# A change to a kernel

A Trainium2 kernel in raw Bass. Each change is traced through the code before it is run; then its result is given, and at the end why.

## The inputs

The reference program's inputs, by name, type and shape:

~~~text
L0_attn_x: float32 [16, 256, 128]
L0_attn_Wq: float32 [128, 128]
L0_attn_Wk: float32 [128, 128]
L0_attn_Wv: float32 [128, 128]
L0_attn_Wbeta: float32 [128, 4]
L0_attn_Wo: float32 [128, 128]
L0_attn_g_norm: float32 [32]
L0_ffn_W_r: float32 [128, 128]
L0_ffn_W_k: float32 [128, 128]
L0_ffn_W_v: float32 [128, 128]
L0_ffn_mu_r: float32 [128]
L0_ffn_mu_k: float32 [128]
L1_attn_Wq: float32 [8, 16, 128, 64]
L1_attn_bq: float32 [8, 16, 64]
L1_attn_Wk: float32 [8, 16, 128, 64]
L1_attn_bk: float32 [8, 16, 64]
L1_attn_Wv: float32 [8, 16, 128, 64]
L1_attn_bv: float32 [8, 16, 64]
L1_attn_Wo: float32 [8, 1024, 128]
L1_attn_bo: float32 [8, 128]
L1_attn_ln1_s: float32 [8, 128]
L1_attn_ln1_b: float32 [8, 128]
L1_attn_W1: float32 [8, 128, 512]
L1_attn_b1: float32 [8, 512]
L1_attn_W2: float32 [8, 512, 128]
L1_attn_b2: float32 [8, 128]
L1_attn_ln2_s: float32 [8, 128]
L1_attn_ln2_b: float32 [8, 128]
L1_ffn_weight: float32 [128, 128]
L1_ffn_ln_gamma: float32 [128]
L1_ffn_ln_beta: float32 [128]
L2_attn_Wq: float32 [128, 128]
L2_attn_bq: float32 [128]
L2_attn_Wk: float32 [128, 128]
L2_attn_bk: float32 [128]
L2_attn_Wv: float32 [128, 128]
L2_attn_bv: float32 [128]
L2_ffn_wi_w: float32 [512, 128]
L2_ffn_wo_w: float32 [128, 512]
L2_ffn_lora_As: float32 [8, 16, 128]
L2_ffn_lora_Bs: float32 [8, 512, 16]
L2_ffn_top_k_indices: int32 [2]
L2_ffn_top_k_values: float32 [2]
L3_attn_Wq: float32 [128, 128]
L3_attn_bq: float32 [128]
L3_attn_Wk: float32 [128, 128]
L3_attn_bk: float32 [128]
L3_attn_Wv: float32 [128, 128]
L3_attn_bv: float32 [128]
L3_attn_Wpos: float32 [128, 128]
L3_attn_Wout: float32 [128, 128]
L3_attn_bout: float32 [128]
L3_attn_u_bias: float32 [16, 8]
L3_attn_v_bias: float32 [16, 8]
L3_attn_ln_gamma: float32 [128]
L3_attn_ln_beta: float32 [128]
L3_ffn_w_gate: float32 [352, 128]
L3_ffn_w_up: float32 [352, 128]
L3_ffn_w_down: float32 [128, 352]
~~~

## The kernel

This version passes the check below. Parts that the changes do not touch are left out, as marked.

~~~python
import math
from contextlib import ExitStack
import concourse.bass as bass
import numpy as np
from concourse import mybir
F32 = mybir.dt.float32
I32 = mybir.dt.int32
BF16 = mybir.dt.bfloat16
ALU = mybir.AluOpType
ACT = mybir.ActivationFunctionType
AX = mybir.AxisListType
P = 128
B, T, D = 16, 256, 128
QT = 4
GT = QT * P
G = B * T // GT
NQ = GT // T
TQ = T // P
# ... lines 19 to 60 left out
class Ev:
    def __init__(self, sem, per=1, credit=0, base=0):
        self.sem, self.per, self.credit, self.base = sem, per, credit, base
    def wait(self, eng, t, k=None):
        eng.wait_ge(self.sem, t * self.per + ((self.per if k is None else k) + self.credit + self.base))
    def wait_free(self, eng, t, k=None):
        eng.wait_ge(self.sem, t * self.per + ((self.per if k is None else k) + self.base))
    def ended(self, groups):
        return self.base + self.credit + groups * self.per
    def grant(self, eng):
        eng.sem_inc(self.sem, self.credit)
class Step:
    def __init__(self, ev, at):
# ... lines 74 to 89 stand in the diff
            if low <= s - lag < high:
                fn(s - lag, (s - lag) % 2)
    opening()
    for layer in range(layers):
        parts = parts_of(layer)
        for s in range(G):
            if s < len(hooks):
                hooks[s](layer)
            slot(parts, s, -G if layer else 0, G)
    for s in range(G, G + 3):
        slot(parts, s, 0, G)
STAGES = ("ffn0", "attn0", "ffn0", "ffn1", "attn1", "ffn1", "ffn2", "attn2", "ffn2", "ffn3", "attn3", "ffn3")
def macaron(nc, A, out, stages=STAGES):
    ctx = ExitStack()
    with ctx:
# ... lines 105 to 109 left out
        evs, after_stage = {}, {"a0": "attn0", "f2": "ffn2"}
        def ev(name, per=1, credit=0, by=None, after=None):
            old = evs.get(after)
            if old:
                e = Ev(old.sem, per, credit, old.ended(G * stages.count(after_stage[after[:2]])) - credit)
# ... lines 115 to 121 left out
        taken = {}
        def stage_memory(stage):
# ... lines 124 to 140 left out
        stats = sb("stats", [P, 2, QT, 6])
# ... lines 142 to 163 left out
        x_written = ev("x_written", credit=2, by="vector")
        ln_stats = ev("ln_stats", per=2)
        ln_rstd = ev("ln_rstd", per=2)
        ln_applied = ev("ln_applied")
        xt_psum = ev("xt_psum", credit=2, by="tensor")
# ... lines 169 to 174 stand in the diff
                return g + n * G
            def stats_dve(g, u):
                if n:
                    x_written.wait(nc.vector, t(g) - G)
                elif isinstance(g, int) and g == 1:
                    nc.vector.wait_ge(loaded, 16)
                for q in range(QT):
                    last = nc.vector.bn_stats(stats[:, u, q, :], tile(g, q))
# ... lines 183 to 185 left out
                for q in range(QT):
                    last = nc.vector.bn_aggr(meanvar[:, u, q, :], stats[:, u, q, :])
                last.then_inc(ln_stats.sem, 1)
            def rstd_pool(g, u):
                ln_stats.wait(nc.gpsimd, t(g))
                apart(nc.gpsimd)
                nc.gpsimd.tensor_scalar(rstd[:, u, :], meanvar[:, u, :, 1], slope, offset, ALU.mult, ALU.add)\
# ... lines 193 to 196 left out
            def apply_dve(g, u):
# ... lines 198 to 209 left out
            def copy_act(g, u):
                xt_psum.wait(nc.scalar, t(g))
# ... lines 212 to 218 stand in the diff
        pos_dram = nc.dram_tensor("pos_dram", (2, 3, P, D), BF16, kind="Internal").ap()
        def gate(eng, n):
            if n:
                return lambda: x_written.wait(eng, n * G - 1)
            return None
# ... lines 224 to 231 left out
        used = set(stages)
        if "ffn0" in used:
            scratch = stage_memory("ffn0")
# ... lines 235 to 255 left out
        def ffn0(n, rep):
            stats_dve, rstd_pool, apply_dve, transpose_pe, copy_act = ln_steps(n, 1e-5)
            def rk_pe(g, u):
# ... lines 259 to 280 left out
            def v_pe(g, u):
# ... lines 282 to 287 left out
            def add_dve(g, u):
# ... lines 289 to 293 left out
                                        ALU.mult).then_inc(f0_mul.sem, 1)
# ... lines 295 to 303 stand in the diff
            w1 = load("w1", [P, P], A["L1_ffn_weight"])
# ... lines 305 to 324 left out
            def ffn1_weights_dve(dve):
                dve.wait_ge(f1_wall, 1)
                steps = [
                    lambda: nc.vector.tensor_scalar(w1s[:, 1:2], bank[:, 5, 2:3], 1.0 / (P * P), None, ALU.mult),
                    lambda: nc.vector.tensor_scalar(w1s[:, 2:3], w1s[:, 1:2], 1e-5, None, ALU.add),
                    lambda: nc.vector.reciprocal(w1s[:, 3:4], w1s[:, 2:3]),
                    lambda: nc.vector.tensor_scalar(w1q[:], w1[:], w1s[:, 3:4], MAGIC, ALU.mult, ALU.add),
# ... lines 332 to 334 left out
                for i, step in enumerate(steps):
                    step().then_inc(f1_wq, 1)
# ... lines 337 to 347 left out
        def ffn1(n, rep):
            stats_dve, rstd_pool, apply_dve, transpose_pe, _ = ln_steps(n, 1e-5, 1e-3)
# ... lines 350 to 376 left out
            def quant_dve(g, u):
# ... lines 378 to 384 left out
            def product_pe(g, u):
                s = g + rep * G
                f1_quant.wait(nc.tensor, s)
                x_written.wait_free(nc.tensor, g + n * G)
# ... lines 389 to 392 left out
            def add_dve(g, u):
                f1_psum.wait(nc.vector, g + rep * G)
                nc.vector.scalar_tensor_tensor(tiles(g), bank[:, 2 + u, :].rearrange("p (q d) -> p q d", q=QT),
                                               f1_s[:, 4:5], tiles(g), ALU.mult, ALU.add)\
                    .then_inc(x_written.sem, 1)
# ... lines 398 to 404 stand in the diff
            programs["scalar"].append(lambda e: over_groups(e, [(0, affine_act)], gate(e, n)))
        FF2, FB2, EXPERTS, RANK = 512, 4, 8, 16
        if "ffn2" in used:
            scratch = stage_memory("ffn2")
# ... lines 409 to 435 left out
            f2_relu0 = ev("f2_relu0", per=FB2)
# ... lines 437 to 462 left out
        def ffn2(n, rep):
            stats_dve, rstd_pool, apply_dve, transpose_pe, copy_act = ln_steps(n, 1e-5)
# ... lines 465 to 474 left out
            def relu_act(g, u):
                s = g + rep * G
                for f in range(FB2):
                    f2_up.wait(nc.scalar, s, f + 1)
                    nc.scalar.activation(f2_a[:, f % 2, :], bank[:, 2 + 2 * (f % 2), :], ACT.Relu)\
                        .then_inc(f2_relu0.sem, 1)
            def relu_dve(g, u):
                s = g + rep * G
                f2_psum.wait_free(nc.vector, s)
                for f in range(FB2):
# ... lines 485 to 488 left out
                    f2_relu0.wait(nc.vector, s, f + 1)
                    nc.vector.scalar_tensor_tensor(f2_h[:, u, f, :], f2_a[:, f % 2, :], topv[:, 0:1],
                                                   f2_b[:, f % 2, :], ALU.mult, ALU.add).then_inc(f2_sum.sem, 1)
            def down_pe(g, u):
                s = g + rep * G
                f2_sum.wait(nc.tensor, s)
                x_written.wait_free(nc.tensor, g + n * G)
# ... lines 496 to 501 left out
            def add_dve(g, u):
# ... lines 503 to 510 stand in the diff
            programs["scalar"].append(lambda e: over_groups(e, [(0, copy_act), (1, relu_act)], gate(e, n)))
# ... lines 512 to 514 left out
        def fp4_steps(src, dst, scale, inv, v, m, nb):
            blocks = lambda a: a.rearrange("p (n k) -> p n k", k=BLOCK)
            spread = lambda a: a.unsqueeze(2).to_broadcast([a.shape[0], nb, BLOCK])
            return [
# ... lines 519 to 525 left out
                lambda: nc.vector.tensor_tensor(v, v, m, ALU.add),
# ... lines 527 to 530 left out
        if "ffn3" in used:
            scratch = stage_memory("ffn3")
# ... lines 533 to 546 left out
            f3_nb = sb("f3_nb", [P, 2, QT])
# ... lines 548 to 557 left out
            f3_upc = scratch("f3_upc", [P, 2, QT, FF3])
            f3_xq = scratch("f3_xq", [P, 2, QT, D])
# ... lines 560 to 566 stand in the diff
            f3_xabs = ev("f3_xabs", after="f2_relu1")
            f3_habs = ev("f3_habs", after="f2_up")
# ... lines 569 to 577 left out
            def ffn3_weights_dve(dve, first, many):
                for j, (w, rows, cols) in list(enumerate(W_JOBS))[first:first + many]:
# ... lines 580 to 583 left out
                    for k, step in enumerate(steps):
                        step().then_inc(f3_wstep, 1)
                        dve.wait_ge(f3_wstep, j * FP4_STEPS + k + 1)
        def ffn3(n, rep):
            stats_dve, rstd_pool, _, _, copy_act = ln_steps(n, 1e-5)
            by_block = lambda a: a.rearrange("p (n k) -> p n k", k=BLOCK)
            spread = lambda a, nb: a.unsqueeze(2).to_broadcast([P, nb, BLOCK])
            def bias_pool(g, u):
                s = g + rep * G
                ln_rstd.wait(nc.gpsimd, g + n * G)
                nc.gpsimd.tensor_tensor(f3_nb[:, u, :], meanvar[:, u, :, 0], rstd[:, u, :], ALU.mult)\
                    .then_inc(f3_bias.sem, 1)
                f3_bias.wait(nc.gpsimd, s, 1)
                apart(nc.gpsimd)
                nc.gpsimd.tensor_scalar(f3_nb[:, u, :], f3_nb[:, u, :], -1.0, None, ALU.mult).then_inc(f3_bias.sem, 1)
            def apply_act(g, u):
                f3_bias.wait(nc.scalar, g + rep * G)
# ... lines 601 to 625 left out
            def x_round_dve(g, u):
# ... lines 627 to 643 left out
            def up_pe(qs):
                def fn(g, u):
                    s = g + rep * G
                    xt_ready.wait(nc.tensor, g + n * G)
                    if n and isinstance(g, int) and g == 0:
                        x_written.wait(nc.tensor, n * G - 1)
# ... lines 650 to 655 left out
            def silu_act(qs):
                def fn(g, u):
                    s = g + rep * G
                    if qs[0] == 0:
                        if n and isinstance(g, int) and g == 0:
                            x_written.wait(nc.scalar, n * G - 1)
# ... lines 662 to 701 left out
            def h_scale_dve(g, u):
# ... lines 703 to 708 left out
            def turn_pe(i):
                r0, rows = F3B[i]
                def fn(g, u):
# ... lines 712 to 714 left out
                    if i == 0:
                        x_written.wait(nc.tensor, g + n * G - 1)
# ... lines 717 to 723 left out
                def fn(g, u):
                    s = g + rep * G
                    if i == 0:
                        f3_psum.wait_free(nc.scalar, s)
                    f3_turned.wait(nc.scalar, s, i + 1)
                    nc.scalar.activation(f3_hT[0:rows, u, i, :], bank[0:rows, 6 + i % 2, :], ACT.Copy)\
                        .then_inc(f3_copied.sem, 1)
# ... lines 731 to 740 left out
            def add_dve(g, u):
# ... lines 742 to 750 stand in the diff
                    (2, turn_pe(2)), (2, down_pe)], gate(e, n)))
            programs["scalar"].append(lambda e: over_groups(
                e, [(2, copy_act), (2, silu_act((0, 1))), (4, copy_h_act(0)), (4, copy_h_act(1)),
                    (2, silu_act((2, 3))), (3, h_abs_act), (4, copy_h_act(2)), (1, x_abs_act), (0, apply_act)]))
        if "attn2" in used:
            scratch = stage_memory("attn2")
# ... lines 757 to 768 left out
            a2_rowr = sb("a2_rowr", [1, 2, P])
# ... lines 770 to 776 stand in the diff
            a2_sum = scratch("a2_sum", [P, 2, QT])
# ... lines 778 to 793 left out
            def rotated(dst, src):
# ... lines 795 to 797 left out
                nc.vector.tensor_tensor(b[:, :, :, 1], a[:, :, :, 1], a[:, :, :, 0], ALU.add).then_inc(a2_wstep, 1)
# ... lines 799 to 814 left out
        def attn2(n, rep):
            stats_dve, rstd_pool, _, _, _ = ln_steps(n, 1e-5)
# ... lines 817 to 820 left out
            def bias_pool(g):
# ... lines 822 to 830 left out
                nc.gpsimd.tensor_scalar(a2_nb[:, u, :], a2_nb[:, u, :], -1.0, None, ALU.mult).then_inc(a2_bias.sem, 1)
# ... lines 832 to 849 left out
            def proj_pe(g):
                u = g % 2
                xt_ready.wait(nc.tensor, g + n * G)
                if g == 0:
                    x_written.wait(nc.tensor, n * G - 1)
# ... lines 855 to 865 left out
            def rope_dve(g):
# ... lines 867 to 869 left out
                for i in range(2):
                    a2_proj.wait(nc.vector, g, i + 1)
                    nc.vector.scalar_tensor_tensor(
# ... lines 873 to 875 left out
                        ALU.add, ALU.mult).then_inc(a2_qkr.sem, 1)
            def values_dve(g):
# ... lines 878 to 880 left out
                nc.vector.tensor_tensor(a2_v[:, g % 3, :, :], bank[:, 4, :].rearrange("p (q d) -> p q d", q=QT),
                                        bv2[:].unsqueeze(1).to_broadcast([P, QT, D]), ALU.add).then_inc(a2_vr.sem, 1)
# ... lines 883 to 895 left out
                def fn(g):
                    a2_s.wait(nc.vector, g, b + 1)
                    if g >= 1:
                        a2_pr.wait(nc.vector, g - 1, b + 1)
                    nc.vector.tensor_reduce(a2_neg[:, b * TQ:(b + 1) * TQ],
                                            bank[:, 5 + b, :].rearrange("p (i t) -> p i t", i=TQ), AX.X, ALU.max,
                                            negate=True).then_inc(a2_negd.sem, 1)
# ... lines 903 to 927 left out
                def fn(g):
                    a2_t.wait(nc.scalar, g, b + 1)
                    if g >= 1:
                        a2_o.wait(nc.scalar, g - 1, b + 1)
                    nc.scalar.activation(a2_pT[:, b, :, :].rearrange("p j t -> p (j t)"), bank[:, 7, :], ACT.Copy)\
                        .then_inc(a2_tc.sem, 1)
                return fn
            def pv_pe(b):
                def fn(g):
                    a2_tc.wait(nc.tensor, g, b + 1)
                    a2_vr.wait(nc.tensor, g)
                    if b == 0:
                        x_written.wait(nc.tensor, g + n * G - 1)
# ... lines 941 to 947 left out
            def inverse_dve(g):
                a2_pr.wait(nc.vector, g)
                if g >= 2:
                    x_written.wait(nc.vector, g + n * G - 2)
                nc.vector.reciprocal(a2_inv[:, g % 2, :], a2_sum[:, g % 2, :]).then_inc(a2_invd.sem, 1)
            def add_dve(g):
                a2_o.wait(nc.vector, g)
                a2_invd.wait(nc.vector, g)
                for q in range(QT):
# ... lines 957 to 970 stand in the diff
                 (1, transpose_pe), (4, pv_pe(1))]))
# ... lines 972 to 975 left out
        if "attn0" in used:
            scratch = stage_memory("attn0")
# ... lines 978 to 1059 left out
        def attn0(n, rep):
            stats_dve, rstd_pool, apply_dve, transpose_pe, copy_act = ln_steps(n, 1e-5)
# ... lines 1062 to 1065 left out
            HEAD_ROWS = range(DK0 - 2, DK0 - 5, -1)
# ... lines 1067 to 1097 left out
            def squares_dve(g):
                a0_kept.wait(nc.vector, g)
                nc.vector.tensor_reduce(a0_rn[:], a0_sq.rearrange("p q (h k) -> p (q h) k", k=DK0),
                                        AX.X, ALU.add).then_inc(a0_ss.sem, 1)
# ... lines 1102 to 1289 left out
                def fn(g):
                    a0_p["x5"].wait(nc.scalar, g, b + 1)
                    src = first_bank(b).rearrange("p (s c) -> p s c", c=64)
                    for j in range(2):
                        last = nc.scalar.activation(a0_X5[blk(2 * j + 1), of_seq(b), blk(j)],
                                                    src[blk(2 * j), :, blk(j)], ACT.Copy)
                    last.then_inc(a0_c["x5"].sem, 1)
# ... lines 1297 to 1309 left out
                def fn(g):
                    a0_p["i21"].wait(nc.scalar, g, b + 1)
                    src = second_bank(b)[:, 0:TQ * H0 * DK0].rearrange("p (s c) -> p s c", c=DK0)
                    nc.scalar.activation(a0_I64[blk(1), of_seq(b), blk(0)], src[0:DK0, :, :], ACT.Copy, scale=-1.0)\
                        .then_inc(a0_c["i21"].sem, 1)
# ... lines 1315 to 1326 left out
                def fn(g):
                    a0_p["it5"].wait(nc.scalar, g, b + 1)
                    src = first_bank(b).rearrange("p (s c) -> p s c", c=64)
                    for j in range(2):
                        last = nc.scalar.activation(a0_It[blk(2 * j), of_seq(b), blk(2 * j + 1)],
                                                    src[blk(j), :, blk(j)], ACT.Copy, scale=-1.0)
                    last.then_inc(a0_c["it5"].sem, 1)
# ... lines 1334 to 1345 left out
                def fn(g):
                    a0_p["x6"].wait(nc.scalar, g, b + 1)
                    src = second_bank(b).rearrange("p (s c) -> p s c", c=64)
                    nc.scalar.activation(a0_X6[64:P, of_seq(b), :], src[0:64, :, :], ACT.Copy)\
                        .then_inc(a0_c["x6"].sem, 1)
                return fn
            def it6_pe(b):
                def fn(g):
                    a0_c["it5"].wait(nc.tensor, g, b + 1)
                    a0_c["x6"].wait(nc.tensor, g, b + 1)
                    for m, i in enumerate(each(b)):
                        last = nc.tensor.matmul(first_bank(b)[0:64, m * 64:(m + 1) * 64], a0_X6[:, i, :],
                                                a0_It[:, i, 64:P], start=True, stop=True)
                    last.then_inc(a0_p["it6"].sem, 1)
                return fn
            def it6_act(b):
                def fn(g):
                    a0_p["it6"].wait(nc.scalar, g, b + 1)
                    src = first_bank(b).rearrange("p (s c) -> p s c", c=64)
                    nc.scalar.activation(a0_It[0:64, of_seq(b), 64:P], src[0:64, :, :], ACT.Copy, scale=-1.0)\
                        .then_inc(a0_c["it6"].sem, 1)
# ... lines 1367 to 1382 left out
                def fn(g):
                    a0_p["e1" if c else "err"].wait(nc.scalar, g, b + 1)
                    if g >= 1 and not c:
                        a0_out.wait(nc.scalar, g - 1)
                    src = first_bank(b) if c else second_bank(b)
                    nc.scalar.activation(a0_err[:, b, c, :], src[:, 0:D], ACT.Copy)\
                        .then_inc(a0_c["e1" if c else "err"].sem, 1)
                return fn
            def state_pe(b):
                def fn(g):
                    a0_c["err"].wait(nc.tensor, g, b + 1)
                    nc.tensor.matmul(first_bank(b)[:, 0:D], a0_k[:, g % 2, b, :], a0_err[:, b, 0, :],
                                     start=True, stop=True).then_inc(a0_p["S"].sem, 1)
                return fn
            def state_act(b):
                def fn(g):
                    a0_p["S"].wait(nc.scalar, g, b + 1)
                    for h in range(H0):
                        last = nc.scalar.activation(a0_S[blk(h), b, blk(h)], first_bank(b)[blk(h), blk(h)], ACT.Copy)
                    last.then_inc(a0_c["S"].sem, 1)
                return fn
            def rest_pe(b):
                def fn(g):
                    q1 = b * TQ + 1
                    a0_c["S"].wait(nc.tensor, g, b + 1)
                    nc.tensor.matmul(second_bank(b)[:, 0:D], a0_T[:, g % 3, 2, q1 * P:(q1 + 1) * P], a0_S[:, b, :],
                                     start=True, stop=False)
                    nc.tensor.matmul(second_bank(b)[:, 0:D], NEG_IDENT, a0_vb[:, g % 2, q1, :],
                                     start=False, stop=True).then_inc(a0_p["r"].sem, 1)
                return fn
            def rest_act(b):
                def fn(g):
                    a0_p["r"].wait(nc.scalar, g, b + 1)
                    nc.scalar.activation(a0_r[:, b, :], second_bank(b)[:, 0:D], ACT.Copy, scale=-1.0)\
                        .then_inc(a0_c["r"].sem, 1)
# ... lines 1418 to 1446 left out
            def square_out_dve(g):
                a0_c["o"].wait(nc.vector, g)
                if g + 2 < G:
                    a0_sub.wait(nc.vector, g + 2, 2 * (DK0 - 2 - HEAD_ROWS[-1]) + 4)
                nc.vector.tensor_tensor(a0_os[:], a0_o[:], a0_o[:], ALU.mult).then_inc(a0_osq.sem, 1)
                a0_osq.wait(nc.vector, g, 1)
                nc.vector.tensor_reduce(a0_orn[:], by_head(a0_os[:]), AX.X, ALU.add).then_inc(a0_osq.sem, 1)
# ... lines 1454 to 1461 left out
            def norm_out_dve(g):
# ... lines 1463 to 1466 left out
            def out_turn_pe(g):
                a0_onorm.wait(nc.tensor, g)
                if g >= 1:
                    x_written.wait(nc.tensor, g - 1 + n * G)
# ... lines 1471 to 1484 left out
            def add_dve(g):
                a0_out.wait(nc.vector, g)
                nc.vector.tensor_tensor(tiles(g), bank[:, 1 - g % 2, :].rearrange("p (q d) -> p q d", q=QT), tiles(g),
                                        ALU.add).then_inc(x_written.sem, 1)
            with_parity = lambda fn: lambda g: fn(g, g % 2)
            def over_slots(parts):
                for s in range(G + 4):
                    for lag, fn in parts:
                        if 0 <= s - lag < G:
                            fn(s - lag)
            def both(step):
# ... lines 1496 to 1501 stand in the diff
                    if i >= 4:
# ... lines 1503 to 1527 left out
            def program_pe(e):
                if n:
                    x_written.wait(e, n * G - 1)
# ... lines 1531 to 1540 left out
            def program_act(e):
                over_slots(
# ... lines 1543 to 1546 left out
                    + [(0, with_parity(copy_act))] + both(lambda b: err_act(b, 1))
                    + [(2, heads_act(0, a0_zq))] + both(o_act))
            def program_dve(e):
                e.wait_ge(consts_loaded, 16 * (len(loads) - FIRST_LOADS))
                attn0_weights_dve(e)
                quantise = lambda first, many: (1, at_first(lambda: ffn3_weights_dve(e, first, many)))
# ... lines 1553 to 1559 stand in the diff
                for a in (a0_Z, a0_It, a0_I02, a0_I64, a0_X5, a0_X6, a0_S):
                    last = nc.gpsimd.memset(a[:], 0.0)
                last.then_inc(a0_zeroed, 1)
            def program_pool(e):
                over_slots([(0, with_parity(rstd_pool)), (0, at_first(clear_pool)), (4, out_pool), (1, unit_pool), (1, values_pool),
# ... lines 1565 to 1573 left out
        if "attn1" in used:
            scratch = stage_memory("attn1")
# ... lines 1576 to 1650 left out
        def attn1(n, rep):
            stats_dve, rstd_pool, apply_dve, transpose_pe, _ = ln_steps(n, 1e-5)
# ... lines 1653 to 1661 left out
            def weights_sync(sp):
# ... lines 1663 to 1683 left out
                if n:
                    x_written.wait(sp, n * G - 1)
# ... lines 1686 to 1696 left out
            def steps(layer):
# ... lines 1698 to 1780 left out
                    def fn(g, u):
                        lns[i]["applied"].wait(nc.tensor, turn(g))
                        for q in range(QT):
                            last = nc.tensor.transpose(bank[:, 0, q * P:(q + 1) * P], a1_xn[:, i, q, :], ident)
                        last.then_inc(lns[i]["back"].sem, 1)
# ... lines 1786 to 1876 left out
                    def fn(g, u):
                        t = turn(g)
                        a1_read["v"].wait(nc.gpsimd, t, i + 1)
                        nc.gpsimd.tensor_tensor(a1_kv[:, i % 4, :], a1_kv[:, i % 4, :], a1_kr[:, i % 4, :],
                                                ALU.mult)\
                            .then_inc(a1_ratio.sem, 1)
# ... lines 1883 to 1895 left out
                def norm_stats_dve(i):
                    def fn(g, u):
# ... lines 1898 to 1901 left out
                        last.then_inc(e["stats"].sem, 1)
                        e["stats"].wait(nc.vector, t, 1)
# ... lines 1904 to 1906 left out
                        last.then_inc(e["stats"].sem, 1)
                    return fn
                def norm_act(i):
                    def fn(g, u):
                        t, e = turn(g), lns[i]
                        e["rstd"].wait(nc.scalar, t)
                        for q in range(QT):
                            last = nc.scalar.activation(a1_xn[:, i, q, :], bank[:, 0, q * P:(q + 1) * P], ACT.Identity,
                                                        scale=a1_rs[:, i, q:q + 1], bias=a1_nm[:, i, q:q + 1])
                        last.then_inc(e["applied"].sem, 1)
# ... lines 1917 to 1938 left out
                def norm_rstd_pool(i):
                    def fn(g, u):
                        t, e = turn(g), lns[i]
                        e["stats"].wait(nc.gpsimd, t)
# ... lines 1943 to 1956 left out
                for w in range(NB1):
# ... lines 1958 to 2002 left out
                    if w == 2 and first_layer:
                        dve.append((-2, stats_dve))
                    if w == 3 and first_layer:
                        dve.append((-2, apply_dve))
# ... lines 2007 to 2012 left out
                    if w == 2 and first_layer:
                        pool.append((-2, rstd_pool))
# ... lines 2015 to 2021 left out
            def fin_pe(g, u):
                a1_f_copied.wait(nc.tensor, g)
                x_written.wait_free(nc.tensor, g + n * G)
                for q in range(QT):
# ... lines 2026 to 2031 stand in the diff
                                        ALU.add).then_inc(x_written.sem, 1)
            def program_pe(e):
                first_turn_pe(0, 0)
                if n:
                    x_written.wait(e, n * G - 1)
                over_layers(e, NL1, lambda layer: steps(layer)[0], NO_HOOKS)
                over_groups(e, [(0, fin_pe)])
            def program_act(e):
                if n:
                    x_written.wait(e, n * G - 1)
# ... lines 2042 to 2081 left out
            def program_dve(e):
                for step in (stats_dve, apply_dve):
                    for g in range(2):
                        step(g, g)
                def bias_qv(layer):
                    if layer:
                        a1_read["q"].wait(e, layer * G - 1)
                        a1_read["v"].wait(e, layer * G - 1)
                    nc.vector.tensor_copy(bq1[:], cols_qk[:, bass.ds((NL1 + layer) * NB1, NB1)])
# ... lines 2091 to 2097 stand in the diff
                over_layers(e, NL1, lambda layer: steps(layer)[3], NO_HOOKS)
                a1_zt.wait(e, NL1 * G - 1)
                over_groups(e, [(0, fin_pool)])
# ... lines 2101 to 2105 left out
        H3, DH3, ST, NS3 = 16, 8, 32, 4
# ... lines 2107 to 2109 left out
        if "attn3" in used:
            scratch = stage_memory("attn3")
            def half_scratch(name, shape):
                return scratch(name, shape[:-1] + [shape[-1] // 2]).bitcast(BF16)
# ... lines 2114 to 2130 left out
            a3_shift = sb("a3_shift", [P, H3])
            shift_row = sb("shift_row", [H3, D])
            shift_rest = sb("shift_rest", [H3, D])
            shift_split = sb("shift_split", [H3, 2, SPLITS, D], BF16)
            wqT3, wkT3, wvT3, woT3 = (sb(f"w3{k}T", [P, P]) for k in ("q", "k", "v", "out"))
            turns += [(w3["q"][:], [(wqT3[:], None)]), (w3["k"][:], [(wkT3[:], SC3)]),
                      (w3["v"][:], [(wvT3[:], None)]), (w3["out"][:], [(woT3[:], None)])]
# ... lines 2138 to 2145 stand in the diff
            a3_pT = scratch("a3_pT", [P, 8, TQ, T])
            a3_ng = scratch("a3_ng", [P, 4, TQ])
            a3_cT = scratch("a3_cT", [P, NQ, NS3, T])
            a3_inv = scratch("a3_inv", [P, TQ, H3])
            a3_cn = scratch("a3_cn", [P, TQ, D])
            a3_cnT = scratch("a3_cnT", [P, T])
            a3_split = half_scratch("a3_split", [P, 2, SPLITS, T])
            a3_rest = scratch("a3_rest", [P, 2, T])
            U3 = H3 * NQ
# ... lines 2155 to 2163 left out
            a3_qk_psum = ev("a3_qk_psum", per=NQ, after="a0_ss")
            a3_v_psum = ev("a3_v_psum", per=NQ, after="a0_rnd")
            a3_x1 = ev("a3_x1", per=2 * NQ, after="a0_proj")
            a3_r1 = ev("a3_r1", per=2 * NQ, after="a0_kept")
            a3_x2 = ev("a3_x2", per=2 * NQ, after="a0_turned")
            a3_x3 = ev("a3_x3", per=2 * NQ, credit=2, by="gpsimd", after="a0_act_step")
            a3_vc = ev("a3_vc", per=NQ, after="a0_unit")
# ... lines 2171 to 2248 left out
        def attn3(n, rep):
            stats_dve, rstd_pool, apply_dve, transpose_pe, _ = ln_steps(n, 1e-5, 1e-5)
# ... lines 2251 to 2257 left out
            def proj_pe(b):
                def fn(g, u):
                    s = g + rep * G
                    xt_ready.wait(nc.tensor, g + n * G)
# ... lines 2262 to 2268 stand in the diff
                        .then_inc(a3_qk_psum.sem, 1)
                    for j in range(TQ):
# ... lines 2271 to 2277 left out
                def fn(g, u):
                    s = g + rep * G
                    a3_qk_psum.wait(nc.scalar, s, b + 1)
                    for k in ks:
                        a3_kept[k].wait_free(nc.scalar, s, 16 * (b + 1))
                        nc.scalar.activation(a3_split[:, k, 0, :], cols(k), ACT.Identity, bias=b3[:, k:k + 1])\
                            .then_inc(a3_x1.sem, 1)
                return fn
            def rest_dve(b, ks):
                def fn(g, u):
                    s = g + rep * G
                    a3_x1.wait(nc.vector, s, 2 * (b + 1))
                    for k in ks:
                        a3_x3.wait_free(nc.vector, s, 2 * b + k + 1)
                        nc.vector.scalar_tensor_tensor(a3_rest[:, k, :], cols(k), b3[:, k:k + 1], a3_split[:, k, 0, :],
                                                       ALU.add, ALU.subtract).then_inc(a3_r1.sem, 1)
# ... lines 2294 to 2305 left out
            def pack_sync(b):
                def fn(g, u):
                    s = g + rep * G
                    a3_s.wait(nc.sync, s - 1, H3 * (b + 1))
# ... lines 2310 to 2326 left out
            def keys_out_act(b):
                def fn(g, u):
                    s = g + rep * G
                    a3_s.wait(nc.scalar, s - 1, H3 * (b + 1))
                    a3_x3.wait(nc.scalar, s, 2 * b + KK + 1)
                    apart(nc.scalar)
                    nc.scalar.dma_start(packed_dram[b, KK].rearrange("i p t -> p i t"), a3_split[:, KK, :, :])\
                        .then_inc(a3_kept[KK].sem, 16)
                return fn
            def keys_in_act(b):
                def fn(g, u):
                    s = g + rep * G
                    a3_kept[KK].wait(nc.scalar, s, 16 * (b + 1))
                    apart(nc.scalar)
                    packed = a3_qkp[:, b, KK, :, :].rearrange("r h t -> r (h t)")
                    nc.scalar.dma_start(packed[0:KP3], by_split(packed_dram[b, KK], T)).then_inc(a3_packed[b], 16)
                return fn
            def values_act(b):
                def fn(g, u):
                    s = g + rep * G
                    a3_v_psum.wait(nc.scalar, s, b + 1)
                    a3_pv.wait(nc.scalar, s - 1, H3 * (b + 1))
                    nc.scalar.activation(a3_v[:, b, :, :, 0:DH3].rearrange("p q h k -> p (q h) k"),
                                         home(u, b)[:, 0:TQ * D].rearrange("p (n k) -> p n k", k=DH3), ACT.Copy)\
                        .then_inc(a3_vc.sem, 1)
# ... lines 2352 to 2368 left out
                def fn(g, u):
                    s = g + rep * G
                    a3_A.wait(nc.vector, s, w + 1)
                    a3_rot.wait_free(nc.vector, s, w + 1)
                    nc.vector.tensor_tensor(a3_m[:, w % 2, :], bank[:, 4, :], table[:, C_COS:C_COS + 2 * T], ALU.mult)\
                        .then_inc(a3_mul.sem, 1)
                return fn
            def rot_pool(w):
                def fn(g, u):
                    s = g + rep * G
                    a3_mul.wait(nc.gpsimd, s, w + 1)
                    a3_s.wait(nc.gpsimd, s, w - 3)
                    nc.gpsimd.tensor_tensor(a3_R[:, w % 4, :], a3_m[:, w % 2, 0:T], a3_m[:, w % 2, T:2 * T], ALU.add)\
                        .then_inc(a3_rot.sem, 1)
# ... lines 2383 to 2398 left out
                def fn(g, u):
                    s = g + rep * G
                    a3_s.wait(nc.vector, s, w + 1)
                    nc.vector.tensor_reduce(a3_ng[:, w % 4, :], bank[:, 6 + w % 2, :].rearrange("p (i t) -> p i t", i=TQ),
                                            AX.X, ALU.max, negate=True).then_inc(a3_neg.sem, 1)
# ... lines 2404 to 2425 left out
            def copy_act(w):
                def fn(g, u):
                    s = g + rep * G
                    a3_turned.wait(nc.scalar, s, w + 1)
                    a3_pv.wait(nc.scalar, s, w - 7)
                    nc.scalar.activation(a3_pT[:, w % 8, :, :].rearrange("p j t -> p (j t)"), bank[:, 2, :], ACT.Copy)\
                        .then_inc(a3_copied.sem, 1)
# ... lines 2433 to 2451 left out
                def fn(g, u):
                    s = g + rep * G
                    a3_pv.wait(nc.scalar, s, w + 1)
                    nc.scalar.activation(a3_cT[:, b, i, :], bank[:, 3, 0:T], ACT.Copy)\
                        .then_inc(a3_ctx.sem, 1)
# ... lines 2457 to 2490 left out
                def fn(g, u):
                    s = g + rep * G
                    a3_normed.wait(nc.tensor, s, b + 1)
                    for j in range(TQ):
                        last = nc.tensor.transpose(home(u, b, tail=True)[:, j * P:(j + 1) * P], a3_cn[:, j, :], ident)
                    last.then_inc(a3_again.sem, 1)
                return fn
            def again_act(b):
                def fn(g, u):
                    s = g + rep * G
                    a3_again.wait(nc.scalar, s, b + 1)
                    nc.scalar.activation(a3_cnT[:], home(u, b, tail=True)[:, 0:T], ACT.Identity, bias=bcol3[:, 4:5])\
                        .then_inc(a3_acopied.sem, 1)
# ... lines 2504 to 2515 left out
            def add_dve(b):
                def fn(g, u):
                    a3_out.wait(nc.vector, g + rep * G, b + 1)
                    at = x[:, bass.ds(g * QT + b * TQ, TQ), :]
                    nc.vector.tensor_tensor(at, bank[:, 5, 0:T].rearrange("p (q d) -> p q d", q=TQ), at, ALU.add)\
                        .then_inc(x_written.sem if b else a3_half.sem, 1)
# ... lines 2522 to 2525 left out
            for w in range(U3):
# ... lines 2527 to 2549 left out
                if v == 13:
                    dve.append((behind[0], add_dve(behind[1])))
                for at, fn in ((6, stats_dve), (10, apply_dve)):
# ... lines 2553 to 2556 left out
                of(act, copy_act, w - 2)
# ... lines 2558 to 2570 left out
                    pool.append((ahead[0], split_pool(ahead[1], v - 3)))
                if w == 7:
# ... lines 2573 to 2579 stand in the diff
                    last = nc.gpsimd.memset(a3_qkp[64:P, b, QQ, :, :], 1.0)
                last.then_inc(a3_cleared, 1)
                e.wait_ge(a3_cleared, 3 * rep + 2)
                nc.gpsimd.memset(a3_v[:, :, :, :, DH3:DH3 + 1], 1.0).then_inc(a3_cleared, 1)
                over_groups(e, pool)
            def program_act(e):
                e.wait_ge(a3_cleared, 3 * rep + 3)
                e.wait_ge(a3_w, 1)
# ... lines 2588 to 2594 stand in the diff
            def program_sync(e):
                for g in range(G):
# ... lines 2597 to 2603 left out
        emit = {"ffn0": ffn0, "ffn1": ffn1, "ffn2": ffn2, "ffn3": ffn3, "attn2": attn2, "attn3": attn3, "attn0": attn0, "attn1": attn1}
        reps = {}
        for n, name in enumerate(stages):
# ... lines 2607 to 2610 left out
        def grant(eng, name):
            for by, e in grants:
                if by == name:
                    e.grant(eng)
        with nc.Block() as block:
            @block.sync
            def _(sp):
# ... lines 2618 to 2626 left out
                for g in range(G):
                    x_written.wait(sp, (len(stages) - 1) * G + g)
# ... lines 2629 to 2644 left out
            def _(dve):
# ... lines 2646 to 2649 left out
                nc.vector.tensor_scalar(mu1[:], mu[:], -1.0, 1.0, ALU.mult, ALU.add).then_inc(mu1_done, 1)
# ... lines 2651 to 2693 left out
~~~

## The check

Each version is built for the chip and then run in the instruction-level simulator with its race detector on. The run must end, and the outputs must be finite and agree with the reference within bounds. A version can fail by a data race, a semaphore race, a deadlock, NaN or inf, wrong values, a read of memory that it has not written, or a refusal by the build. The simulator fills memory that was never written with NaN and refuses most reads of bytes that still belong to an earlier tile.

## Change 1, to the kernel above

~~~diff
--- before.py
+++ after.py
@@ -74,16 +74,18 @@
         self.sem, self.ev, self.at = ev.sem, ev, at
     def wait(self, eng, t, b=None):
         self.ev.wait(eng, t, self.at[(b or len(self.at)) - 1])
-def over_groups(eng, parts, gate=None, opening=None):
+def over_groups(eng, parts, gate=None, opening=None, closing=None, gate_at=1):
     most = max(lag for lag, _ in parts)
     if opening:
         opening()
     for s in range(G + most):
-        if s == most and gate:
+        if s == min(gate_at, most) and gate:
             gate()
         for lag, fn in parts:
             if 0 <= s - lag < G:
                 fn(s - lag, (s - lag) % 2)
+        if closing:
+            closing(G + most - 1 - s)
 def over_layers(eng, layers, parts_of, hooks, opening=lambda: None):
     def slot(parts, s, low, high):
         for lag, fn in parts:
@@ -169,6 +171,19 @@
         xt_ready = ev("xt_ready", credit=2, by="scalar")
         def apart(eng):
             eng.sem_inc(passed[eng.engine], 1)
+        begun, early = set(), {}
+        def once(name, n, fn):
+            def step(g, u):
+                if (name, n, g) not in begun:
+                    begun.add((name, n, g))
+                    fn(g, u)
+            early[n, name] = step
+            return step
+        def begin_early(n, name):
+            one_only = name == "apply" and stages[n + 1:n + 2] in (("attn0",), ("attn3",))
+            for g in range(1 if one_only else 2):
+                if (n + 1, name) in early:
+                    early[n + 1, name](g, g)
         def ln_steps(n, eps, again=None):
             slope, offset = (1.0, eps) if again is None else (1.0 + again, eps * again)
             def t(g):
@@ -212,7 +227,7 @@
                 nc.scalar.activation(xT[:, u, :, 1:1 + T],
                                      bank[:, u, :].rearrange("p (s t) -> p s t", s=NQ), ACT.Copy)\
                     .then_inc(xt_ready.sem, 1)
-            return stats_dve, rstd_pool, apply_dve, transpose_pe, copy_act
+            return once("stats", n, stats_dve), rstd_pool, once("apply", n, apply_dve), transpose_pe, copy_act
         programs = {"tensor": [], "vector": [], "scalar": [], "gpsimd": [], "sync": []}
         shift_dram = nc.dram_tensor("shift_dram", (2, 3, 16, D), BF16, kind="Internal").ap()
         packed_dram = nc.dram_tensor("packed_dram", (NQ, 2, 3, P, T), BF16, kind="Internal").ap()
@@ -295,9 +310,14 @@
                 f0_mul.wait(nc.vector, s)
                 nc.vector.scalar_tensor_tensor(tiles(g), rv, 0.5, tiles(g), ALU.mult, ALU.add)\
                     .then_inc(x_written.sem, 1)
-            programs["vector"].append(lambda e: over_groups(e, [(0, stats_dve), (1, apply_dve), (4, add_dve)]))
+            def closing(left):
+                if left in (1, 2):
+                    begin_early(n, "stats" if left == 2 else "apply")
+            programs["vector"].append(lambda e: over_groups(e, [(0, stats_dve), (1, apply_dve), (4, add_dve)],
+                                                            closing=closing))
             programs["gpsimd"].append(lambda e: over_groups(e, [(0, rstd_pool)]))
-            programs["tensor"].append(lambda e: over_groups(e, [(0, transpose_pe), (1, rk_pe), (2, v_pe)], gate(e, n)))
+            programs["tensor"].append(lambda e: over_groups(e, [(0, transpose_pe), (1, rk_pe), (2, v_pe)], gate(e, n),
+                                                            gate_at=0))
             programs["scalar"].append(lambda e: over_groups(e, [(0, copy_act), (1, act)], gate(e, n)))
         if "ffn1" in used:
             scratch = stage_memory("ffn1")
@@ -398,7 +418,8 @@
             programs["vector"] += [
                 lambda e: over_groups(e, [(0, stats_dve), (1, apply_dve), (2, max_dve)]),
                 scale_dve,
-                lambda e: over_groups(e, [(0, quant_dve), (2, add_dve)])]
+                lambda e: over_groups(e, [(0, quant_dve), (2, add_dve)],
+                                      closing=lambda left: begin_early(n, "stats") if left == 1 else None)]
             programs["gpsimd"].append(lambda e: over_groups(e, [(0, rstd_pool)]))
             programs["tensor"] += [lambda e: over_groups(e, [(0, transpose_pe)]), scale_pe,
                                    lambda e: over_groups(e, [(0, product_pe)], gate(e, n))]
@@ -503,8 +524,11 @@
                 f2_psum.wait(nc.vector, g + rep * G)
                 nc.vector.scalar_tensor_tensor(tiles(g), bank[:, 6 + u, :].rearrange("p (q d) -> p q d", q=QT),
                                                0.5, tiles(g), ALU.mult, ALU.add).then_inc(x_written.sem, 1)
+            def closing(left):
+                if left in (1, 2):
+                    begin_early(n, "stats" if left == 2 else "apply")
             programs["vector"].append(lambda e: over_groups(
-                e, [(0, stats_dve), (1, apply_dve), (3, relu_dve), (4, add_dve)]))
+                e, [(0, stats_dve), (1, apply_dve), (3, relu_dve), (4, add_dve)], closing=closing))
             programs["gpsimd"].append(lambda e: over_groups(e, [(0, rstd_pool)]))
             programs["tensor"].append(lambda e: over_groups(
                 e, [(0, transpose_pe), (1, up_pe), (2, down_pe)], gate(e, n)))
@@ -560,7 +584,7 @@
             f3_hq = scratch("f3_hq", [P, 2, QT, FF3])
             f3_hT = scratch("f3_hT", [P, 2, len(F3B), GT])
             f3_wstep = sem("f3_wstep")
-            f3_bias = ev("f3_bias", per=2, after="f2_relu0")
+            f3_bias = ev("f3_bias", per=2)
             FP4_MADE = 8
             f3_xstep = ev("f3_xstep", per=FP4_MADE)
             f3_hstep = ev("f3_hstep", per=FP4_MADE)
@@ -742,9 +766,14 @@
                 f3_psum.wait(nc.vector, g + rep * G)
                 nc.vector.scalar_tensor_tensor(tiles(g), bank[:, 7, :].rearrange("p (q d) -> p q d", q=QT),
                                                0.5, tiles(g), ALU.mult, ALU.add).then_inc(x_written.sem, 1)
+            early.pop((n, "apply"))
+            def closing(left):
+                if left == 1:
+                    begin_early(n, "stats")
+                    begin_early(n, "apply")
             programs["vector"].append(lambda e: over_groups(
                 e, [(3, h_product_dve), (0, stats_dve), (3, h_norm_dve), (1, x_norm_dve), (3, h_round_dve),
-                    (1, x_round_dve), (4, add_dve), (3, h_scale_dve)]))
+                    (1, x_round_dve), (4, add_dve), (3, h_scale_dve)], closing=closing))
             programs["gpsimd"].append(lambda e: over_groups(e, [(0, rstd_pool), (0, bias_pool)]))
             programs["tensor"].append(lambda e: over_groups(
                 e, [(0, transpose_pe), (0, up_pe((0, 1))), (2, turn_pe(0)), (2, turn_pe(1)), (0, up_pe((2, 3))),
@@ -770,7 +799,7 @@
             a2_b = sb("a2_b", [P, 2])
             turns += [(wq2[:], [(a2_w[:, 0, :], SC2)]), (wk2a[:], [(a2_w[:, 1, :], None)]),
                       (wv2[:], [(a2_wv[:], None)])]
-            a2_nb = scratch("a2_nb", [P, 2, QT])
+            a2_nb = f3_nb
             a2_qk = scratch("a2_qk", [P, 2, 2, GT])
             a2_v = scratch("a2_v", [P, 3, QT, D])
             a2_neg = scratch("a2_neg", [P, QT])
@@ -957,14 +986,17 @@
                     last = nc.vector.scalar_tensor_tensor(tile(g, q), bank[:, 1, q * D:(q + 1) * D],
                                                           a2_inv[:, g % 2, q:q + 1], tile(g, q), ALU.mult, ALU.add)
                 last.then_inc(x_written.sem, 1)
+            early.pop((n, "apply"))
             def over_slots(parts):
                 for s in range(G + 5):
                     for lag, fn in parts:
                         if 0 <= s - lag < G:
                             fn(s - lag)
+            def begin_next(name):
+                return lambda g: begin_early(n, name) if g == G - 1 else None
             programs["vector"].append(lambda e: over_slots(
                 [(3, max_dve(0)), (3, max_dve(1)), (5, add_dve), (0, first_stats_dve), (2, rope_dve), (2, values_dve),
-                 (3, inverse_dve)]))
+                 (3, inverse_dve), (3, begin_next("stats")), (4, begin_next("apply"))]))
             programs["gpsimd"].append(lambda e: over_slots([(0, bias_pool)]))
             programs["tensor"].append(lambda e: over_slots(
                 [(3, scores_pe(0)), (3, scores_pe(1)), (4, turn_pe(0)), (2, proj_pe), (4, turn_pe(1)), (4, pv_pe(0)),
@@ -1496,6 +1528,8 @@
                 return [(3, step(b)) for b in range(NQ)]
             def at_first(fn):
                 return lambda g: fn() if g == 0 else None
+            def at_last(fn):
+                return lambda g: fn() if g == G - 1 else None
             def turns_pe():
                 nc.tensor.wait_ge(f3_wstep, FP4_STEPS * len(W_JOBS))
                 for i, (src, _) in enumerate(turns[FIRST_TURNS:]):
@@ -1553,7 +1587,8 @@
                 rows = lambda first, last: (2, substitute_dve(range(first, last - 1, -1)))
                 over_slots(
                     [(0, with_parity(stats_dve)), (3, mask_dve), (2, substitute_dve(HEAD_ROWS)), (3, turn_blocks_dve),
-                     (4, square_out_dve), (1, squares_dve), quantise(0, 2), rows(HEAD_ROWS[-1] - 1, 22), (4, norm_out_dve), rows(21, 15),
+                     (4, square_out_dve), (1, squares_dve), quantise(0, 2), rows(HEAD_ROWS[-1] - 1, 22), (4, norm_out_dve),
+                     (4, at_last(lambda: begin_early(n, "stats"))), (4, at_last(lambda: begin_early(n, "apply"))), rows(21, 15),
                      (1, unit_dve), (0, with_parity(apply_dve)), rows(14, 5), quantise(2, 3), (1, diag_dve), quantise(5, 2), (1, at_first(sums_dve)), rows(4, 0), (2, at_first(weights_dve)), (4, add_dve)])
             def clear_pool():
                 x_written.wait(nc.gpsimd, n * G - 1)
@@ -2026,6 +2061,8 @@
                     last = nc.tensor.transpose(bank[:, 2 + u, q * P:(q + 1) * P], a1_fin[:, u, q * P:(q + 1) * P],
                                                ident)
                 last.then_inc(a1_f_turned.sem, 1)
+            def begin_next(name):
+                return lambda g, u: begin_early(n, name) if g == 0 else None
             def fin_dve(g, u):
                 a1_f_turned.wait(nc.vector, g)
                 nc.vector.tensor_tensor(tiles(g), bank[:, 2 + u, :].rearrange("p (q d) -> p q d", q=QT), tiles(g),
@@ -2091,7 +2128,7 @@
                     nc.vector.tensor_copy(bv1[:], cols_v1[:, bass.ds(layer * NB1, NB1)]).then_inc(a1_bias_own, 1)
                     e.wait_ge(a1_bias_own, layer + 1)
                 over_layers(e, NL1, lambda layer: steps(layer)[2], [bias_qv])
-                over_groups(e, [(0, fin_dve)])
+                over_groups(e, [(0, fin_dve), (4, begin_next("stats")), (6, begin_next("apply"))])
             def program_pool(e):
                 for g in range(2):
                     rstd_pool(g, g)
@@ -2138,8 +2175,10 @@
             pos_split = sb("pos_split", [P, 2, SPLITS, D], BF16)
             pos_rest = sb("pos_rest", [P, D])
             a3_pos = sb("a3_pos", [KA3, 2, H3, D], BF16)
-            a3_qkp = half_scratch("a3_qkp", [P, NQ, 2, H3, T])
-            a3_v = scratch("a3_v", [P, NQ, TQ, H3, ST])
+            taken["attn3 cleared"] = taken["ffn3"]
+            cleared = stage_memory("attn3 cleared")
+            a3_qkp = cleared("a3_qkp", [P, NQ, 2, H3, T // 2]).bitcast(BF16)
+            a3_v = cleared("a3_v", [P, NQ, TQ, H3, ST])
             a3_m = scratch("a3_m", [P, 2, 2 * T])
             a3_R = scratch("a3_R", [P, 4, T])
             a3_p = scratch("a3_p", [P, 4, TQ, T])
@@ -2262,7 +2301,7 @@
                     if b:
                         a3_half.wait_free(nc.tensor, s)
                     else:
-                        x_written.wait(nc.tensor, g + n * G - 2)
+                        x_written.wait(nc.tensor, g + n * G - (2 if g else 1))
                     moving = xT[:, u, b, 1:1 + T]
                     nc.tensor.matmul(bank[:, 5, 0:T], wqT3[:], moving, start=True, stop=True)
                     nc.tensor.matmul(bank[:, 5, T:2 * T], wkT3[:], moving, start=True, stop=True)\
@@ -2573,7 +2612,7 @@
                     pool.append((0, rstd_pool))
             def program_pool(e):
                 if n:
-                    x_written.wait(e, n * G - 1)
+                    x_written.wait(e, (n - 1) * G)
                 nc.gpsimd.memset(a3_v[:], 0.0).then_inc(a3_cleared, 1)
                 e.wait_ge(a3_cleared, 3 * rep + 1)
                 for b in range(NQ):
@@ -2588,7 +2627,7 @@
                 over_groups(e, act)
             def program_dve(e):
                 e.wait_ge(a3_w, 1)
-                over_groups(e, dve)
+                over_groups(e, dve, closing=lambda left: begin_early(n, "stats") if left == 1 else None)
             def program_pe(e):
                 e.wait_ge(a3_pos_loaded, 16 * 4)
                 over_groups(e, pe)
~~~

### Trace

1. Hunks in order.
 - `over_groups`: gains `closing` and `gate_at=1`; the gate fires at `s == min(gate_at, most)` instead of `s == most`.
 - `once`, `begin_early`: memo on (name, n, g), used for `stats` and `apply`.
 - ffn0: closing calls, PE `gate_at=0`.
 - ffn1: early stats at left 1.
 - ffn2: stats at left 2, apply at left 1.
 - `f3_bias`: its own semaphore instead of `f2_relu0`'s.
 - ffn3: `early.pop((n, "apply"))`, both calls at left 1.
 - `a2_nb = f3_nb`, a plain `sb` buffer.
 - attn2, attn0, attn1, attn3: early calls near the end of the DVE program.
 - attn3: `a3_qkp` and `a3_v` start at `taken["ffn3"]`; the g=0 PE wait becomes `n*G-1`; the Pool wait becomes `(n-1)*G`.

2. Constants: GT=512, G=8, NQ=2, TQ=2. In ffn0, most=4 and s runs 0..11. `closing(G+most-1-s)` gives 2 after s=9 and 1 after s=10. So the next stats(0) and stats(1) are issued after s=9, apply after s=10, and add(7) at s=11.

3. Could early stats read x too soon? `x_written.wait(nc.vector, t(g) - G)` asks for groups 0 and 1 of the current stage. add(0) was at s=4 and add(1) at s=5, so both have been issued and the wait covers their completion. In attn1 the call is at lag 4 with g=0, after fin_dve(0..4), and the same wait holds.

4. Does the memo skip a needed call or repeat one? The key holds n and g. The next stage's own step at g=0 returns without emitting, and ln_stats still counts one group per g in order 0, 1, 2. For attn0 and attn3 only apply(0) is early, and apply(1) follows in its own place. ffn3 and attn2 remove their apply entry after `ln_steps(n)` has registered it, so no DVE apply is emitted for them.

5. meanvar and rstd reuse. The next stats(0) overwrites `meanvar[:, 0]`, last used by group 6. In ffn2 after s=9, apply_dve(7) was issued at s=8 and had to have rstd(7), which the Pool made after rstd(6). In ffn3 after s=10, x_norm_dve(7) ran at s=8, downstream of apply_act(7) and bias_pool(7). In attn2 the call is at s=10 after max_dve on group 7, downstream of its projection. These reads are past.

6. Deadlock over rstd: early apply waits on the next stage's rstd_pool(0), queued behind the Pool's current work.
 - In ffn0, ffn2 and ffn3 the Pool has only rstd and bias, all fed by stats already issued.
 - In attn1 apply comes at s=6, after fin_dve(6). The Pool must pass fin_pool(7), whose double buffer at most needs a turn such as fin_pe(5). `x_written.wait_free(nc.tensor, g + n*G)` leaves out the credit of 2, so it asks for group 3, already added. Even fin_pe(7) asks only for group 5.
 - In attn0 apply follows norm_out_dve(7); the lag-4 out_pool(7) needs nothing later that is printed.
 - In attn3 the Pool first waits for `(n-1)*G`, group 0 of the previous stage, written at s=4. rstd_pool(0) must precede everything built on g=0 there. No cycle appears.

7. PE starts early: the next transposes write banks 0 and 1 before add(7). ffn2's add reads `bank[:, 6 + u]`, ffn3's bank 7, attn2's bank 1. attn2's last adds: apply is at slot s=11 (lag 4), and add_dve(7) is at s=12, reading bank 1. The next ffn2 PE does transpose(0) into bank 0 at s=0, then gate at s=1 waits for x_written(n*G-1) before transpose(1) writes bank 1. The new gate position closes this; the old one at s=2 would not have.

8. attn0's add reads `bank[:, 1 - g % 2]`: bank 0 for g=7. ffn0's transpose(0) writes bank 0, and `gate_at=0` puts the wait ahead of it. attn1's fin_dve reads banks 2 and 3, so ffn1's ungated transposes into 0 and 1 do not meet it. ffn1's add uses `2 + u`, also clear; its ungated `product_pe` comes later under `gate(e, n)`.

9. Scalar work: copy_act(0) writes `xT[:, 0]`, last read by the old stage's matmuls. It waits on xt_psum, incremented by a transpose behind them; the Trainium skill's TensorE page says matmuls complete in program order. relu_act(0) has lag 1, and the gate at s=1 stands ahead of it, so ffn2's scratch is written after the old stage ends.

10. Pool work: bias_pool now runs before the old stage ends. Its sole printed target is `f3_nb`, outside stage memory, and `a2_nb` moves there too. In stages 6 to 9 attn2 and ffn3 are separated by a whole ffn2, so they do not share live values. On `f2_relu0` an early Pool increment would have met DVE's wait; the separate semaphore removes that.

11. ffn3's ACT list has no gate: apply_act(0) at s=0, x_abs_act(0) at s=1. After ffn2 (n=8), stats are issued before relu_dve(7). `f3_xabs` still follows `f2_relu1`. Is x_abs_act held back? Its body, the f2_relu1 uses and its output buffer are left out. silu_act and up_pe carry printed waits on `n*G-1`. This place stays open.

12. attn3's memory: the Pool zeroes `a3_v` (8192 bytes) and sets part of `a3_qkp` (32768 bytes) to 1.0 while ffn3 runs. They start past ffn3's extent if `taken` holds the extent; that helper is left out. The remaining attn3 scratch is roughly 47 KiB, and ffn3's four printed arrays plus hidden ones are of that order; the overlap cannot be settled. The wait on ffn3's group 0 puts ffn2 entirely behind. The other scratch writers hang on proj_pe, whose g=0 wait is now `n*G-1`, matching the early apply.

13. Weighing: every printed access started early is held by a gate, a private buffer or a semaphore. The riskiest printed one is transpose(1) against attn2's add_dve(7) on bank 1, closed by `if s == min(gate_at, most) and gate`. The unprinted x_abs_act with `f3_xabs` is the main doubt and would appear as a semaphore race. The forecast is a pass, with moderate confidence.

Verdict before the run: it passes the check (chance of passing: 57 in 100).

### Result

The version passed the check. It also gave the right result on a Trainium2 chip.

## Why change 1 passed

A near version failed with a semaphore race:

~~~text
SemaphoreRace: DVE (I-30345) waits for semaphore $135 f2_relu0 >= 61, which can be met by Activation (I-42163) (incremented it to 61) and also by Pool (I-49781) (incremented it to 63): on hardware the wait may pass after either.
~~~

From that version to this one:

~~~diff
--- before.py
+++ after.py
@@ -181,5 +181,5 @@
             return step
         def begin_early(n, name):
-            one_only = name == "apply" and stages[n + 1:n + 2] == ("attn0",)
+            one_only = name == "apply" and stages[n + 1:n + 2] in (("attn0",), ("attn3",))
             for g in range(1 if one_only else 2):
                 if (n + 1, name) in early:
@@ -585,5 +585,5 @@
             f3_hT = scratch("f3_hT", [P, 2, len(F3B), GT])
             f3_wstep = sem("f3_wstep")
-            f3_bias = ev("f3_bias", per=2, after="f2_relu0")
+            f3_bias = ev("f3_bias", per=2)
             FP4_MADE = 8
             f3_xstep = ev("f3_xstep", per=FP4_MADE)
~~~

The rule comes from the message: a wait must not be one that can be met by one engine's increment and also by that of another, unordered engine. In ffn2, `closing` now issues ffn3's stats(0) and stats(1) after slot 9, while `relu_dve` for group 7 runs at slot 10. ffn3's Pool list has no gate, so `bias_pool` can run while ffn2's last group is unfinished. What keeps this right is `f3_bias = ev("f3_bias", per=2)`, a semaphore of its own.

The near version kept `after="f2_relu0"`. Two ffn2 stages of 8 groups at `per=FB2` end that semaphore at 64. The DVE wait for >= 61 is group 15 of the 16, f = 0 (15*4 + 1). ACT brought it to 61 and Pool to 63, so the wait could be met by either; the printed Pool code that increments `f3_bias.sem`, there the same semaphore, is `bias_pool`. Before the change, the next stage's stats followed all of ffn2's DVE work in queue order, so Pool could not arrive early.

The near version also differed in `one_only` for attn3; its message says nothing about that line. The other tight place is attn2's last add on bank 1. Its reader is covered by the gate at slot 1, ahead of ffn2's transpose(1). A failure without that gate is not run.

The trace in hindsight. The forecast was right. Step 10 decided it: an early Pool increment on `f2_relu0` would have met DVE's wait, which is the near version's message. Step 13 nevertheless ranked bank 1 as the riskiest printed place and took `x_abs_act` with `f3_xabs` as its main doubt.

Step 8 is false in "ungated `product_pe`": its list has most = 0, so `min(gate_at, most)` is 0 and the gate stands before its first group.

The slots 9, 10 and 11 and the sizes 8192, 32768 and about 47 KiB recount correctly. Steps 11 and 12 rested on left-out lines, `x_abs_act` and `stage_memory`; "of that order" for ffn3's arrays was a guess. The pass shows no reported race on `f3_xabs` or in the cleared arrays.

To carry over. When a stage's first steps are issued before the previous stage ends, check every semaphore that continues an earlier stage's one through `after=`: the new incrementer must still be ordered behind the old one's last waits, or behind the increments that those waits count.
